# A change to a kernel

A Trainium2 kernel in raw Bass. Each change is traced through the code before it is run; then its result is given, and at the end why.

## The inputs

From the reference program:

~~~python
kernel_name = 'mk_adaln_d1_jaxref_r4_2ade34'
~~~

The reference program's inputs, by name, type and shape:

~~~text
L0_attn_x: float32 [2, 2048, 256]
L0_attn_qkv_w: float32 [768, 256]
L0_attn_out_w: float32 [256, 256]
L0_attn_hex_w: float32 [6, 256]
L0_attn_hamming_lambda_logit: float32 []
L0_attn_q6_w: float32 [6, 256]
L0_attn_transforms: float32 [7, 6, 6]
L0_attn_transform_weights: float32 [16, 7]
L0_attn_scale_logit: float32 []
L0_attn_sips_alpha: float32 [1]
L0_attn_sips_beta: float32 [1]
L0_ffn_rw1: float32 [256, 1024]
L0_ffn_rb1: float32 [1024]
L0_ffn_rw2: float32 [1024, 8]
L0_ffn_rb2: float32 [8]
L0_ffn_w1: float32 [8, 256, 1024]
L0_ffn_b1: float32 [8, 1024]
L0_ffn_w2: float32 [8, 1024, 256]
L0_ffn_b2: float32 [8, 256]
L0_c: float32 [2, 256]
L0_wmod: float32 [256, 1536]
~~~

## The kernel

This version passes the check below. Parts that the changes do not touch are left out, as marked.

~~~python
from contextlib import ExitStack
import concourse.bass as bass
from concourse import mybir
ACT = mybir.ActivationFunctionType
ALU = mybir.AluOpType
F32 = mybir.dt.float32
F32R = mybir.dt.float32r
U32 = mybir.dt.uint32
AX_X = mybir.AxisListType.X
ds = bass.ds
P = 128
B, T, D, H, HD, NT, HEX = 2, 2048, 256, 16, 16, 7, 6
NTOK = B * T
HID, E, TOPK = 1024, 8, 2
KC = D // P
BLK = 512
TPB = BLK // P
NBLK = T // BLK
NTILE = NTOK // P
HG = 4
NG = H // HG
NIT = B * NG
ROWS = 64
HROWS = 2 * HEX
BIAS_ROWS = 4 * HROWS + 2
VW = 32
SAFE = 60.0
EPS = 1e-5
NET = -(-(NTOK * TOPK // P + E) // 2) * 2
ROWS_E = NET * P
REGION = NTOK + P
VOID = E * REGION
PAY = D + 4
DIFF_PROB, SECOND_PROB, FIRST_EXPERT, TOKEN = range(D, PAY)
LW = 32
N_RBLK = B * NBLK
# ... lines 37 to 41 left out
STEPS = [step for qb in range(NBLK) for step in
         [(qb, [(kt, 0, 0, BLK)]) for kt in range(TPB * qb)] + diagonal_steps(qb)]
NSTEP = len(STEPS)
LAST_OF = {qb: max(s for s, (q, _) in enumerate(STEPS) if q == qb) for qb in range(NBLK)}
FIRST_OF = {qb: min(s for s, (q, _) in enumerate(STEPS) if q == qb) for qb in range(NBLK)}
LAST_USE = {c: max(s for s, (_, pieces) in enumerate(STEPS) if any(piece[0] // TPB == c for piece in pieces))
            for c in range(NBLK)}
DIAG = [s for s, (qb, pieces) in enumerate(STEPS) if pieces[0][0] >= TPB * qb]
PE_LEAD = 3
DVE_LEAD = 2
NBUF = 4
assert NSTEP % NBUF == 0
def first_column(step):
    return min(column for _, column, _, _ in STEPS[step][1])
def build(nc, a, out):
# ... lines 57 to 66 stand in the diff
    with ExitStack() as ctx:
        modrow = ctx.enter_context(nc.sbuf_tensor("modrow", [P, B * 6 * D], F32))
        ident = ctx.enter_context(nc.sbuf_tensor("ident", [P, P], F32))
        scal = ctx.enter_context(nc.sbuf_tensor("scal", [P, 16], F32))
        with ExitStack() as c2:
            x_sb = c2.enter_context(nc.sbuf_tensor("x_sb", [P, NTILE * D], F32))
            stats = c2.enter_context(nc.sbuf_tensor("stats", [P, NTILE * 2], F32))
            rstd = c2.enter_context(nc.sbuf_tensor("rstd", [P, NTILE], F32))
            lattice = c2.enter_context(nc.sbuf_tensor("lattice", [HEX, H * HEX], F32))
            stage_modulation(nc, a, modrow, ident, scal, x_sb, stats, rstd, lattice)
            stage_projection(nc, a, dram, modrow, ident, scal, x_sb, lattice)
        stage_attention(nc, dram, scal)
        sb = lambda scope, n, shape, dt=F32: scope.enter_context(nc.sbuf_tensor(n, shape, dt))
        tile_expert = sb(ctx, "tile_expert", [P, NET], U32)
        expert_f = sb(ctx, "expert_f", [P, NET])
        tile_row = sb(ctx, "tile_row", [P, NET], U32)
# ... lines 83 to 89 stand in the diff
            stats2 = sb(c2, "stats2", [P, NTILE * 2])
            rstd2 = sb(c2, "rstd2", [P, NTILE])
            stage_output(nc, a, dram, modrow, ident, rows_sb, stats2, rstd2, token_f, blank, out)
            stage_router(nc, a, dram, modrow, ident, rows_sb, stats2, rstd2, token_f, routed, scattered, w1,
                         w1_in, out)
# ... lines 95 to 102 stand in the diff
    with ExitStack() as ctx:
        sb = lambda n, s, dt=F32: ctx.enter_context(nc.sbuf_tensor(n, s, dt))
        sem = lambda n: ctx.enter_context(nc.semaphore(n))
        wmod = sb("wmod", [P, KC, 6 * D])
        c_t = sb("c_t", [P, KC, B])
        c_silu = sb("c_silu", [P, KC, B])
        c_wide = sb("c_wide", [P, KC, B, P])
# ... lines 110 to 114 left out
        trans = sb("trans", [HEX, NT, HEX])
        tw = sb("tw", [HEX, H, NT])
        tw_max = sb("tw_max", [HEX, H])
        tw_sum = sb("tw_sum", [HEX, H])
        lat_term = sb("lat_term", [HEX, H, HEX])
        mod_ps = ctx.enter_context(nc.psum_tensor("mod_ps", [P, B * 6 * D], F32))
# ... lines 121 to 128 left out
        block = ctx.enter_context(nc.Block())
# ... lines 130 to 134 left out
        def _(sp):
            sp.dma_start(c_t[:, :, :], a["c_t"].rearrange("(k p) b -> p k b", p=P)).then_inc(c_in, 16)
            sp.dma_start(ident[:, :], a["ident"]).then_inc(small_in, 16)
            sp.dma_start(scal[:, 0:4], a["scalars"].partition_broadcast(P)).then_inc(small_in, 16)
            sp.dma_start(trans[:, :, :], a["transforms"]).then_inc(small_in, 16)
            sp.dma_start(tw[:, :, :].rearrange("p h t -> p (h t)"),
                         a["transform_weights"].partition_broadcast(HEX)).then_inc(small_in, 16)
# ... lines 142 to 161 left out
        def _(pe):
            pe.wait_ge(w_in, 16)
            pe.wait_ge(wide_done, 1)
            for b in range(B):
# ... lines 166 to 172 left out
        def _(dve):
# ... lines 174 to 179 left out
            dve.tensor_copy(c_wide[:, :, :, :],
                            c_silu[:, :, :].rearrange("p k (b o) -> p k b o", o=1).broadcast_to([P, KC, B, P])
# ... lines 182 to 200 left out
            then_wait(dve.tensor_scalar(tw_sum[:, :], tw_sum[:, :], scal[0:HEX, LAT_SCALE:LAT_SCALE + 1], None,
# ... lines 202 to 205 left out
            lat3 = lattice[:, :].rearrange("p (h e) -> p h e", e=HEX)
            for t in range(NT):
                dst = lat3 if t == 0 else lat_term[:, :, :]
                then_wait(dve.tensor_tensor(dst, trans[:, t:t + 1, :].broadcast_to([HEX, H, HEX]),
                                            tw[:, :, t:t + 1].broadcast_to([HEX, H, HEX]), ALU.mult))
# ... lines 211 to 227 left out
            for b in range(B):
                for part in range(6):
                    cols = slice((b * 6 + part) * D, (b * 6 + part + 1) * D)
                    if part % 3 == 0:
                        dve.tensor_copy(modrow[:, cols], mod_ps[:, cols])
                    elif part % 3 == 1:
                        dve.tensor_scalar(modrow[:, cols], mod_ps[:, cols], 1.0, None, ALU.add)
                    else:
                        then_wait(dve.tensor_copy(gate[:, :], mod_ps[:, cols]))
# ... lines 237 to 239 left out
                        then_wait(dve.tensor_scalar(gate_sign[:, :], mod_ps[:, cols], 0.0, 2.0,
                                                    ALU.is_ge, ALU.mult))
                        then_wait(dve.scalar_tensor_tensor(modrow[:, cols], gate_sign[:, :], -1.0,
                                                           gate_abs[:, :], ALU.add, ALU.mult))
def stage_projection(nc, a, dram, modrow, ident, scal, x_sb, lattice):
    with ExitStack() as ctx:
        sb = lambda n, s, dt=F32: ctx.enter_context(nc.sbuf_tensor(n, s, dt))
        ps = lambda n, s: ctx.enter_context(nc.psum_tensor(n, s, F32))
        sem = lambda n: ctx.enter_context(nc.semaphore(n))
        wqkv = sb("wqkv", [P, KC, 3 * D])
        wcode = sb("wcode", [P, KC, HROWS])
        head_sum = sb("head_sum", [H * HEX, H])
        soft_sum = sb("soft_sum", [HROWS, H])
# ... lines 253 to 255 left out
        qk_hi = sb("qk_hi", [P, 4, BLK], F32R)
        qk_lo = sb("qk_lo", [P, 4, BLK], F32R)
        code = sb("code", [HROWS, BLK])
        w_hi = sb("w_hi", [HROWS, BLK], F32R)
        w_lo = sb("w_lo", [HROWS, BLK], F32R)
        soft = sb("soft", [HROWS, BLK])
        s_hi = sb("s_hi", [HROWS, BLK], F32R)
        s_lo = sb("s_lo", [HROWS, BLK], F32R)
        soft_abs = sb("soft_abs", [HROWS, BLK])
        l_hi = sb("l_hi", [H * HEX, BLK], F32R)
        l_lo = sb("l_lo", [H * HEX, BLK], F32R)
        lat_abs = sb("lat_abs", [H * HEX, BLK])
        guard = sb("guard", [H, BLK])
        g_hi = sb("g_hi", [H, BLK], F32R)
        g_lo = sb("g_lo", [H, BLK], F32R)
        v_st = sb("v_st", [P, TPB, H, VW])
# ... lines 272 to 280 left out
        code_ready, hi_ready, lo_ready, v_ready, lat_act, soft_ready, soft_abs_ready = (
            sem("code_ready"), sem("hi_ready"), sem("lo_ready"), sem("v_ready"), sem("lat_act"),
            sem("soft_ready"), sem("soft_abs_ready"))
        w_ready, s_ready, lat_ready, guard_step, g_ready = (
            sem("w_ready"), sem("s_ready"), sem("lat_ready"), sem("guard_step"), sem("g_ready"))
# ... lines 286 to 296 stand in the diff
                sp.sem_inc(s, ST_0)
            sp.dma_start(wcode[:, :, :], a["code_wt"].rearrange("(k p) n -> p k n", p=P)).then_inc(w_in, 16)
            sp.dma_start(wqkv[:, :, :], a["qkv_wt"].rearrange("(k p) n -> p k n", p=P)).then_inc(w_in, 16)
            sp.dma_start(head_sum[:, :], a["head_sum"]).then_inc(w_in, 16)
            sp.dma_start(soft_sum[:, :], a["soft_sum"]).then_inc(w_in, 16)
            with sp.Fori(0, B) as b, sp.Fori(0, NBLK) as c:
# ... lines 303 to 339 stand in the diff
        @block.gpsimd
        def _(pool):
            pool.sem_inc(h_ready, H_0)
            with pool.Fori(0, B) as b, pool.Fori(0, NBLK) as c:
                for t in range(TPB):
# ... lines 345 to 347 left out
                    pool.tensor_tensor(xm[:, :], x_sb[:, ds(tile * D, D)], modrow[:, ds(b * (6 * D) + D, D)],
# ... lines 349 to 352 left out
                    pool.tensor_tensor(h[:, t, :], xm[:, :], modrow[:, ds(b * (6 * D), D)],
                                       ALU.add).then_inc(h_ready, 1)
        @block.tensor
        def _(pe):
# ... lines 357 to 359 left out
            with pe.Fori(0, B * NBLK) as i:
                pe.wait_ge(v_ready, i + V_0)
                for t in range(TPB):
                    pe.wait_ge(h_ready, i * TPB + (t + 1 + H_0))
                    for k in range(KC):
                        tr = pe.transpose(tv_ps[:, k * BLK + t * P:k * BLK + (t + 1) * P],
                                          h[:, t, k * P:(k + 1) * P], ident[:, :])
# ... lines 367 to 369 left out
                for k in range(KC):
                    mm = pe.matmul(code_ps[0:HROWS, :], wcode[:, k, :], h_t[:, k, :],
# ... lines 372 to 381 left out
                pe.matmul(lat_ps[0:H * HEX, :], lattice[:, :], code[0:HEX, :],
# ... lines 383 to 390 left out
                pe.matmul(code_ps[0:H, :], head_sum[:, :], lat_abs[:, :], start=True, stop=False)
                pe.matmul(code_ps[0:H, :], soft_sum[:, :], soft_abs[:, :], start=False, stop=True
                          ).then_inc(guard_mm, 1)
        @block.scalar
        def _(act):
            act.sem_inc(soft_abs_ready, SABS_0)
            with act.Fori(0, B * NBLK) as i:
# ... lines 398 to 401 left out
                act.activation(code[:, :], code_ps[0:HROWS, :], ACT.Tanh).then_inc(code_ready, 1)
                for m in range(4):
                    act.wait_ge(qk_mm, i * 4 + (m + 1))
                    act.wait_ge(st_qk[m], i * (16 * N_QK) + ST_0)
                    act.activation(qk_hi[:, m, :], qk_ps[:, m * BLK:(m + 1) * BLK], ACT.Copy,
# ... lines 407 to 410 left out
                act.activation(soft_abs[:, :], soft[:, :], ACT.Abs).then_inc(soft_abs_ready, 1)
                act.wait_ge(lat_mm, i + 1)
                act.activation(lat_abs[:, :], lat_ps[0:H * HEX, :], ACT.Abs)
                act.wait_ge(st_l, i * (16 * N_L) + ST_0)
                act.activation(l_hi[:, :], lat_ps[0:H * HEX, :], ACT.Copy).then_inc(lat_act, 1)
        @block.vector
        def _(dve):
# ... lines 418 to 420 left out
            dve.memset(v_st[:, :, :, HD:VW], 1.0).then_inc(v_ready, V_0)
            with dve.Fori(0, B * NBLK) as i:
                dve.wait_ge(code_ready, i + 1)
                dve.wait_ge(st_w, i * (16 * N_W) + ST_0)
                dve.tensor_copy(w_hi[:, :], code[:, :]).then_inc(w_ready, 1)
                dve.wait_ge(soft_abs_ready, i + SABS_0)
                dve.tensor_scalar(soft[:, :], code[:, :], scal[0:HROWS, HALF_LAM:HALF_LAM + 1], None,
                                  ALU.mult).then_inc(soft_ready, 1)
                dve.wait_ge(w_ready, i * 2 + 1)
                dve.tensor_tensor(w_lo[:, :], code[:, :], w_hi[:, :].bitcast(F32), ALU.subtract
                                  ).then_inc(w_ready, 1)
                dve.wait_ge(soft_ready, i + 1)
                dve.wait_ge(st_s, i * (16 * N_S) + ST_0)
                dve.tensor_copy(s_hi[:, :], soft[:, :]).then_inc(s_ready, 1)
                dve.wait_ge(s_ready, i * 2 + 1)
                dve.tensor_tensor(s_lo[:, :], soft[:, :], s_hi[:, :].bitcast(F32), ALU.subtract
                                  ).then_inc(s_ready, 1)
                for m in range(4):
                    dve.wait_ge(hi_ready, i * 4 + (m + 1))
                    dve.scalar_tensor_tensor(qk_lo[:, m, :], qk_ps[:, m * BLK:(m + 1) * BLK],
                                             scal[:, INV_BETA:INV_BETA + 1] if m < 2 else 1.0,
                                             qk_hi[:, m, :].bitcast(F32), ALU.mult, ALU.subtract
                                             ).then_inc(lo_ready, 1)
                dve.wait_ge(lat_act, i + 1)
                dve.tensor_tensor(l_lo[:, :], lat_ps[0:H * HEX, :], l_hi[:, :].bitcast(F32), ALU.subtract
                                  ).then_inc(lat_ready, 1)
                dve.wait_ge(v_mm, i + 1)
                dve.wait_ge(st_v, i * (16 * N_V) + ST_0)
                dve.tensor_copy(v_st[:, :, :, 0:HD],
                                tv_ps[:, :].rearrange("p (t h d) -> p t h d", t=TPB, h=H)).then_inc(v_ready, 1)
                dve.wait_ge(guard_mm, i + (GMM_0 + 1))
                dve.tensor_scalar(guard[:, :], code_ps[0:H, :], -1.0, scal[0:H, ROOM:ROOM + 1],
                                  ALU.mult, ALU.add).then_inc(guard_step, 1)
                dve.wait_ge(guard_step, i * 2 + (GUARD_0 + 1))
                dve.wait_ge(st_g, i * (16 * N_G) + ST_0)
# ... lines 456 to 459 left out
def stage_attention(nc, dram, scal):
    with ExitStack() as ctx:
        sb = lambda n, s, dt=F32: ctx.enter_context(nc.sbuf_tensor(n, s, dt))
        ps = lambda n, s: ctx.enter_context(nc.psum_tensor(n, s, F32))
        sem = lambda n: ctx.enter_context(nc.semaphore(n))
        k_st = sb("k_st", [P, HG // 2, T], F32R)
        q_mv = sb("q_mv", [P, HG, T], F32R)
        w_st = sb("w_st", [P, T], F32R)
        u_mv = sb("u_mv", [P, HG, T], F32R)
        v_sb = sb("v_sb", [P, T // P, HG * VW])
        probs = sb("probs", [P, NBUF, HG, BLK])
        o_sb = sb("o_sb", [P, 2, BLK])
        raw_ps = ps("raw_ps", [P, HG, BLK])
        bil_ps = ps("bil_ps", [P, 2, BLK])
        o_ps = ps("o_ps", [P, BLK])
        pad_ready, zeroed, waited = sem("pad_ready"), sem("zeroed"), sem("a_waited")
        loaded = [sem(f"loaded{c}") for c in range(NBLK)]
        raw_mm, bil_mm, pv_mm = sem("raw_mm"), sem("bil_mm"), sem("pv_mm")
        tanh_ready, sum_ready, exp_ready, mask_ready = (
            sem("tanh_ready"), sem("sum_ready"), sem("exp_ready2"), sem("mask_ready"))
# ... lines 480 to 501 stand in the diff
                         ).then_inc(loaded[c], 16)
        def store_out(sp, it, qb):
            sp.wait_ge(o_ready, it * NBLK + (O_0 + qb + 1))
            sp.dma_start(dram["o_t"][ds(it * P, P), qb * BLK:(qb + 1) * BLK],
                         o_sb[:, qb % 2, :]).then_inc(o_stored[qb % 2], 16)
# ... lines 507 to 526 left out
        def _(pool):
            for c in range(NBLK):
                for mv in (q_mv, u_mv):
                    pool.memset(mv[:, :, c * BLK:(c + 1) * BLK].bitcast(U32), 0).then_inc(zeroed, 1)
            with pool.Fori(0, NIT) as it:
                for s in DIAG:
                    pool.wait_ge(exp_ready, it * NSTEP + (s + 1))
                    pool.sem_inc(waited, 1)
                    for _, column, _, _ in STEPS[s][1]:
                        tri = probs[:, s % NBUF, :, column:column + P]
                        mask = pool.affine_select(out=tri, in_=tri, compare_op=ALU.is_ge, fill=0.0, base=0,
                                                  pattern=[[0, HG], [1, P]], channel_multiplier=-1)
                    mask.then_inc(mask_ready, 1)
        @block.tensor
        def _(pe):
            pe.sem_inc(pv_mm, PV_0)
            def raw_scores(it, s):
                qb, pieces = STEPS[s]
                if s == FIRST_OF[qb]:
                    pe.wait_ge(loaded[qb], it * (16 * N_LOADS) + 16 * N_LOADS)
                pe.wait_ge(tanh_ready, it * NSTEP + (s + TANH_0))
                for kt, column, query, width in pieces:
                    for hd in range(HG):
                        mm = pe.matmul(raw_ps[:, hd, column:column + width],
                                       k_st[:, hd // 2, kt * P:(kt + 1) * P],
                                       q_mv[:, hd, qb * BLK + query:qb * BLK + query + width],
                                       start=True, stop=True)
                mm.then_inc(raw_mm, 1)
            def bilinear(it, s, heads):
                qb, pieces = STEPS[s]
                for hd in heads:
                    pe.wait_ge(sum_ready, it * (HG * NSTEP) + (HG * s + hd - 1 + SUM_0))
                    for kt, column, query, width in pieces:
                        mm = pe.matmul(bil_ps[:, hd % 2, column:column + width], w_st[:, kt * P:(kt + 1) * P],
                                       u_mv[:, hd, qb * BLK + query:qb * BLK + query + width],
                                       start=True, stop=True)
                    mm.then_inc(bil_mm, 1)
            def weighted_values(it, s):
# ... lines 565 to 567 left out
                else:
                    pe.wait_ge(exp_ready, it * NSTEP + (s + 1))
                if s == FIRST_OF[qb]:
                    pe.wait_ge(o_ready, it * NBLK + (qb + O_0))
                for kt, column, query, width in pieces:
                    for hd in range(HG):
# ... lines 574 to 577 left out
                mm.then_inc(pv_mm, 1)
# ... lines 579 to 598 left out
        def _(act):
            act.sem_inc(tanh_ready, TANH_0)
            def tanh(it, s):
                first = first_column(s)
                act.wait_ge(raw_mm, it * NSTEP + (s + 1))
                act.wait_ge(pv_mm, it * NSTEP + (PV_0 + s + 1 - NBUF))
                act.activation(probs[:, s % NBUF, :, first:BLK], raw_ps[:, :, first:BLK], ACT.Tanh
                               ).then_inc(tanh_ready, 1)
            def exp(it, s):
                first = first_column(s)
                act.wait_ge(sum_ready, it * (HG * NSTEP) + (HG * (s + 1) + SUM_0))
# ... lines 610 to 623 left out
        def _(dve):
            dve.memset(w_st[0:ROWS, :].bitcast(F32), 1.0).then_inc(pad_ready, 1)
            dve.memset(w_st[ROWS:P, :].bitcast(F32), 0.0).then_inc(pad_ready, 1)
            dve.sem_inc(sum_ready, SUM_0)
            dve.sem_inc(o_ready, O_0)
            def score_sums(it, s):
                first = first_column(s)
                dve.wait_ge(tanh_ready, it * NSTEP + (s + 1 + TANH_0))
                for hd in range(HG):
                    dve.wait_ge(bil_mm, it * (HG * NSTEP) + (HG * s + hd + 1))
# ... lines 634 to 637 left out
            def evacuate(it, qb):
                dve.wait_ge(pv_mm, it * NSTEP + (PV_0 + LAST_OF[qb] + 1))
# ... lines 640 to 664 left out
def stage_output(nc, a, dram, modrow, ident, rows_sb, stats2, rstd2, token_f, blank, out):
    with ExitStack() as ctx:
        sb = lambda n, s, dt=F32: ctx.enter_context(nc.sbuf_tensor(n, s, dt))
        ps = lambda n, s: ctx.enter_context(nc.psum_tensor(n, s, F32))
        sem = lambda n: ctx.enter_context(nc.semaphore(n))
# ... lines 670 to 690 left out
        def _(sp):
            ov = dram["o_t"].rearrange("(z g p) t -> z p g t", g=NG, p=P)
            def load(m, u, active):
                if active(0):
                    sp.wait_ge(o_tr_mm, m + (OTR_0 - OB + 1))
                    sp.sem_inc(waited, 1)
                    src = ov[ds(m // (NBLK * TPB), 1), :, :, ds(m % (NBLK * TPB) * P, P)]
                    sp.dma_start(o_t[:, u % OB, :, :], src.rearrange("z p g t -> (z p) g t")
                                 ).then_inc(o_in[u % OB], 16)
# ... lines 700 to 705 left out
            sp.dma_start(dram["x_rows"][VOID:VOID + P, :], blank[:, :]).then_inc(blank_stored, 16)
            sp.dma_start(out[NTOK:NTOK + P, :], blank[:, 0:D]).then_inc(blank_stored, 16)
# ... lines 708 to 758 left out
        def _(dve):
            dve.sem_inc(attn_ready, ATTN_0)
            dve.sem_inc(gated_ready, GATED_0)
            dve.memset(blank[:, :], 0.0).then_inc(blank_ready, 1)
            dve.wait_ge(x_in, 32)
            dve.wait_ge(blank_ready, 1)
            dve.tensor_copy(blank[:, TOKEN:PAY], token_f[:, NTILE:NTILE + 1]).then_inc(blank_ready, 1)
            def step(m, u, active):
                if active(0):
                    heads = o_tr_ps[:, u % 2, :].rearrange("p (h v) -> p h v", v=VW)
# ... lines 769 to 771 left out
                    dve.reciprocal(rden[:, :], heads[:, :, HD]).then_inc(rden_ready, 1)
# ... lines 773 to 782 left out
                if active(3):
                    n = m - 3
                    dve.wait_ge(x1_ready, n + (X1_0 + 1))
                    dve.bn_stats(bn[:, ds(n * 6, 6)], rows_sb[:, ds(n * PAY, D)]).then_inc(stats_ready, 1)
# ... lines 787 to 798 left out
def stage_router(nc, a, dram, modrow, ident, rows_sb, stats2, rstd2, token_f, routed, scattered, w1, w1_in,
                 out):
    with ExitStack() as ctx:
        sb = lambda n, s, dt=F32: ctx.enter_context(nc.sbuf_tensor(n, s, dt))
        ps = lambda n, s: ctx.enter_context(nc.psum_tensor(n, s, F32))
        sem = lambda n: ctx.enter_context(nc.semaphore(n))
# ... lines 805 to 812 left out
        before = sb("r_before", [P, P])
# ... lines 814 to 831 left out
        row = sb("r_row", [P, TPB, E])
# ... lines 833 to 860 left out
        def _(sp):
# ... lines 862 to 874 left out
            for e in range(E):
                sp.dma_start(w1v[:, e], a["w1"][e].rearrange("(k p) n -> p k n", p=P)).then_inc(w1_in, 16)
        @block.tensor
        def _(pe):
            def step(m, u, active):
                if active(4):
                    pe.wait_ge(log_ready, m - 4 + (LOG_0 + 1))
                    pe.transpose(lgt_ps[:, 0:P], log_sb[:, :], ident[:, :]).then_inc(lgt_mm, 1)
# ... lines 883 to 947 left out
        def _(pool):
            for n in range(N_RBLK):
                pool.wait_ge(h2_kept, n + 1 + H2K_0)
                pool.wait_ge(place_ready, n + 1 + PL_0)
                for t in range(TPB):
                    for s in range(TOPK):
                        tile = n * TPB + t
                        j = tile * TOPK + s
                        pool.indirect_dma_start(dram["x_rows"],
                                                bass.IndirectOffsetOnAxis(ap=place[:, j:j + 1], axis=0),
                                                rows_sb[:, tile * PAY:(tile + 1) * PAY], None).then_inc(scattered, 16)
        @block.vector
        def _(dve):
            def place_rows(n):
# ... lines 962 to 977 left out
                rows = block_rows(n)
                dve.tensor_copy(rows[:, :, DIFF_PROB], prob_diff[:, :])
                dve.tensor_scalar(rows[:, :, SECOND_PROB], prob_diff[:, :], -0.5, 0.5, ALU.mult, ALU.add)
                dve.tensor_copy(rows[:, :, FIRST_EXPERT], index_f[:, :, 0])
                dve.wait_ge(row_step, n * N_ROW + 4)
                dve.tensor_copy(place[:, ds(n * SLOTS, SLOTS)], place_f[:, :]).then_inc(place_ready, 1)
            def choose(n):
                dve.wait_ge(lgt_mm, n + 1)
                dve.tensor_tensor(logits[:, :, :], lgt_ps[:, 0:P].rearrange("p (t e) -> p t e", e=LW)[:, :, 0:E],
                                  rb2[:, :].rearrange("p (o e) -> p o e", o=1).broadcast_to([P, TPB, E]),
# ... lines 988 to 1001 left out
                dve.tensor_tensor(hot[:, :, :, :].rearrange("p t s e -> p (t s) e"),
                                  index_f[:, :, :].rearrange("p t (s o) -> p (t s) o", o=1
                                                             ).broadcast_to([P, SLOTS, E]),
                                  expert_iota[:, :].rearrange("p (o e) -> p o e", o=1).broadcast_to([P, SLOTS, E]),
# ... lines 1006 to 1013 left out
            def normalise(m, u):
                dve.wait_ge(tr_mm, m + (TR_0 - 1))
                dve.wait_ge(h2_kept, m + (H2K_0 - 1))
                for t in range(TPB):
                    tile = m * TPB + t
                    mod = m // NBLK * (6 * D)
                    dve.tensor_scalar(xn[:, 0, :], rows_sb[:, ds(tile * PAY, D)], rstd2[:, ds(tile, 1)],
                                      stats2[:, ds(tile * 2, 1)], ALU.mult, ALU.add).then_inc(ln_step, 1)
                    dve.wait_ge(ln_step, tile * 2 + 1)
                    dve.wait_ge(h2_ready, tile + H2_0)
                    dve.tensor_tensor(xn[:, 1, :], xn[:, 0, :], modrow[:, ds(mod + 4 * D, D)],
                                      ALU.mult).then_inc(ln_step, 1)
                    dve.wait_ge(ln_step, tile * 2 + 2)
                    dve.tensor_tensor(h2_blk[:, u % 2, t, :], xn[:, 1, :], modrow[:, ds(mod + 3 * D, D)],
# ... lines 1028 to 1054 left out
            dve.wait_ge(seen_ready, 1)
            dve.wait_ge(w_in, 128)
            dve.tensor_copy(rw1_hi[:, :], rw1[:, :]).then_inc(rw1_split, 1)
            dve.wait_ge(rw1_split, 1)
            dve.tensor_tensor(rw1_lo[:, :], rw1[:, :], rw1_hi[:, :].bitcast(F32), ALU.subtract
                              ).then_inc(rw1_split, 1)
# ... lines 1061 to 1067 stand in the diff
        all_ones = sb("all_ones", [P, P])
        tile_first = sb("tile_first", [P, NET])
        count = sb("count", [P, E])
        count_i = sb("count_i", [P, E], U32)
        padded = sb("padded", [P, E])
        start = sb("start", [P, 2, E])
# ... lines 1074 to 1078 left out
        tot_ps = ctx.enter_context(nc.psum_tensor("tot_ps", [P, BLK], F32))
        c_in, sums_mm, pads_ready, chain = sem("dc_in"), sem("sums_mm"), sem("pads_ready"), sem("dispatch_chain")
        block = ctx.enter_context(nc.Block())
        @block.sync
        def _(sp):
# ... lines 1084 to 1090 stand in the diff
            sp.dma_start(b2[:, :], a["b2"].partition_broadcast(P)).then_inc(w2_in, 16)
        @block.tensor
        def _(pe):
            pe.wait_ge(c_in, 48)
            pe.matmul(tot_ps[:, 0:E], all_ones[:, :], routed[:, :], start=True, stop=True).then_inc(sums_mm, 1)
        @block.vector
        def _(dve):
# ... lines 1098 to 1102 left out
            wide = lambda ap, shape: ap.broadcast_to(shape)
# ... lines 1104 to 1106 left out
            then_wait(dve.tensor_scalar(count[:, :], tot_ps[:, 0:E], float(P - 1), None, ALU.add))
            then_wait(dve.tensor_copy(count_i[:, :], count[:, :]))
# ... lines 1109 to 1112 left out
            side = 0
            for d in (1, 2, 4):
                dve.tensor_copy(start[:, 1 - side, 0:d], start[:, side, 0:d])
                then_wait(dve.tensor_tensor(start[:, 1 - side, d:], start[:, side, d:],
                                            start[:, side, 0:E - d], ALU.add))
                side = 1 - side
            ends = start[:, side, :]
# ... lines 1120 to 1123 left out
            then_wait(dve.tensor_reduce(expert_f[:, :], passed[:, :, :], AX_X, ALU.add))
            then_wait(dve.tensor_scalar(expert_f[:, :], expert_f[:, :], float(E - 1), None, ALU.min))
            dve.tensor_copy(tile_expert[:, :], expert_f[:, :])
# ... lines 1127 to 1131 left out
            then_wait(dve.tensor_tensor(row_f[:, :], row_f[:, :], tile_first[:, :], ALU.add))
            dve.tensor_scalar(tile_row[:, :], row_f[:, :], float(VOID), None, ALU.min)
        @block.gpsimd
        def _(pool):
            pool.wait_ge(pads_ready, 1)
            for e in range(E):
# ... lines 1138 to 1144 stand in the diff
        ps = lambda n, s: ctx.enter_context(nc.psum_tensor(n, s, F32))
        sem = lambda n: ctx.enter_context(nc.semaphore(n))
        HC = HID // P
        rows = sb("rows", [P, 2, PAY])
        TR = 4
        late = sb("late", [P, TR])
# ... lines 1151 to 1170 left out
        block = ctx.enter_context(nc.Block())
        XTR_0, RT_0, FC1_0, HID_0, HTR_0, HT_0, FC2_0, YS_0, Y_0, META_0, FREE_0 = 2, 1, 2, 1, 2, 1, 2, 1, TR, 2, TR
        @block.sync
        def _(sp):
            def step(m, u, active):
                if active(0):
                    sp.wait_ge(x_tr_mm, m + (XTR_0 - 1))
                    sp.wait_ge(meta_ready, m + (META_0 - 1))
                    row = sp.value_load(tile_row[0:1, ds(m, 1)], min_val=0, max_val=VOID)
                    sp.dma_start(rows[:, u % 2, :], dram["x_rows"][ds(row, P), :]).then_inc(rows_in[u % 2], 16)
# ... lines 1181 to 1194 left out
        def _(pe):
# ... lines 1196 to 1199 left out
            pe.wait_ge(w1_in, 16 * E)
            def expert_of(n):
                return pe.value_load(tile_expert[0:1, ds(n, 1)], min_val=0, max_val=E - 1)
            def step(m, u, active):
                if active(0):
                    pe.wait_ge(rows_in[u % 2], (m // 2) * 16 + 16)
                    pe.wait_ge(rows_t_ready, m + RT_0)
                    for k in range(KC):
                        tr = pe.transpose(x_tr_ps[:, k * P:(k + 1) * P], rows[:, u % 2, k * P:(k + 1) * P],
                                          ident[:, :])
                    tr.then_inc(x_tr_mm, 1)
                if active(1):
# ... lines 1212 to 1215 left out
                    for half in range(HID // BLK):
                        for k in range(KC):
                            mm = pe.matmul(fc1_ps[:, half * BLK:(half + 1) * BLK], rows_t[:, p, k * P:(k + 1) * P],
                                           w1[:, ds(e * (KC * HID) + (k * HID + half * BLK), BLK)],
                                           start=(k == 0), stop=(k == KC - 1))
                    mm.then_inc(fc1_mm, 1)
                if active(2):
                    n, p = m - 2, u % 2
                    pe.wait_ge(hid_ready, n + (HID_0 + 1))
                    pe.wait_ge(hid_t_ready, n + HT_0)
                    for hc in range(HC):
                        tr = pe.transpose(h_tr_ps[:, hc * P:(hc + 1) * P], hid[:, p, hc * P:(hc + 1) * P],
                                          ident[:, :])
                    tr.then_inc(h_tr_mm, 1)
                if active(3):
# ... lines 1231 to 1237 stand in the diff
                        mm = pe.matmul(fc2_ps[:, 0:D], hid_t[:, p, hc * P:(hc + 1) * P],
                                       w2[:, ds(e * (HC * D) + hc * D, D)], start=(hc == 0), stop=(hc == HC - 1))
                    mm.then_inc(fc2_mm, 1)
            skewed(pe, NET, 3, 2, step)
# ... lines 1242 to 1248 stand in the diff
                    act.wait_ge(h_tr_mm, n + (HTR_0 + 1))
                    act.wait_ge(fc2_mm, n + (FC2_0 - 1))
                    e = act.value_load(tile_expert[0:1, ds(n, 1)], min_val=0, max_val=E - 1)
                    for hc in range(HC):
                        cols = slice(hc * P, (hc + 1) * P)
                        silu = act.activation(hid_t[:, p, cols], h_tr_ps[:, cols], ACT.Silu,
                                              bias=b1[:, ds(e * HC + hc, 1)])
# ... lines 1256 to 1258 left out
        def _(dve):
# ... lines 1260 to 1264 left out
            gates = [modrow[:, (6 * b + 5) * D:(6 * b + 6) * D] for b in range(B)]
            dve.tensor_tensor(gates[1], gates[1], gates[0], ALU.subtract).then_inc(gate_diff_ready, 1)
            dve.wait_ge(gate_diff_ready, 1)
            def expert_of(n):
                return dve.value_load(tile_expert[0:1, ds(n, 1)], min_val=0, max_val=E - 1)
            def step(m, u, active):
# ... lines 1271 to 1279 left out
                if active(3):
# ... lines 1281 to 1287 left out
                    dve.tensor_tensor(y[:, p, :], fc2_ps[:, 0:D], b2[:, ds(e * D, D)], ALU.add
# ... lines 1289 to 1293 left out
                if active(0):
                    k = u % TR
                    col = lambda c: rows[:, u % 2, c:c + 1]
# ... lines 1297 to 1300 left out
                    dve.tensor_scalar(late[:, k:k + 1], col(TOKEN), float(T), None, ALU.is_ge)
                    dve.tensor_copy(token[:, k:k + 1], col(TOKEN))
                    dve.tensor_scalar(share[:, 0, k:k + 1], col(FIRST_EXPERT), expert_f[:, ds(m, 1)],
# ... lines 1304 to 1308 left out
INPUTS = ["x", "c_t", "wmod", "ident", "scalars", "transforms", "transform_weights", "qkv_wt", "code_wt",
          "head_sum", "soft_sum", "out_wt", "rw1", "rw2", "rb1_cols", "rb2", "before", "ones", "iota",
          "region_base", "pad_base", "token_rows",
          "w1", "w2", "b1_cols", "b2"]
def kernel(**inputs):
# ... lines 1314 to 1320 left out
    given = {
        "x": flat(arr("attn_x").reshape(NTOK, D)),
        "c_t": flat(arr("c").T),
# ... lines 1324 to 1326 left out
        "transform_weights": flat(arr("attn_transform_weights").reshape(H * NT)),
# ... lines 1328 to 1355 left out
~~~

## The check

Each version is built for the chip and then run in the instruction-level simulator with its race detector on. The run must end, and the outputs must be finite and agree with the reference within bounds. A version can fail by a data race, a semaphore race, a deadlock, NaN or inf, wrong values, a read of memory that it has not written, or a refusal by the build. The simulator fills memory that was never written with NaN and refuses most reads of bytes that still belong to an earlier tile. The race detector takes semaphore waits and drains, with what follows from them, as order. Queue order serves between TensorE's matmuls and transposes, except in the row-tile case below; on another engine it does not order a compute instruction's write after an earlier compute instruction's read, whatever the distance. It also counts as data races, when nothing orders them, two engines on one PSUM bank and 32-partition quadrant, reads included; two matmuls from different row tiles of one tiling mode into one bank and quadrant; and two Pool instructions in which different Q7 cores both read or both write the same 16 partitions, the cores being counted from each operand's start partition. A wait on an engine's compute instruction covers its earlier compute instructions. Most reads of SBUF or PSUM bytes last written under another tensor's name are refused, padding included.

## Change 1, to the kernel above

~~~diff
--- before.py
+++ after.py
@@ -57,10 +57,12 @@
     dram = {}
     def scratch(name, shape, dt=F32):
         dram[name] = nc.dram_tensor(name, shape, dt, kind="Internal").ap()
-    scratch("q_split", (B * H * ROWS, T))
-    scratch("k_split", (B * H * ROWS, T))
-    scratch("u_split", (B * H * ROWS, T))
-    scratch("w_split", (B * ROWS, T))
+    scratch("q_split", (B * H * 2 * HD, T))
+    scratch("k_split", (B * H * 2 * HD, T))
+    scratch("lat_split", (B * H * 4 * HEX, T))
+    scratch("soft_split", (B * 4 * HEX, T))
+    scratch("code_split", (B * 2 * 4 * HEX, T))
+    scratch("guard_split", (B * H * 2, T))
     scratch("v_rows", (B * T, H * VW))
     scratch("o_t", (NIT * P, T))
     scratch("x_rows", (VOID + P, PAY))
@@ -83,7 +85,8 @@
         token_f = sb(ctx, "token_f", [P, NTILE + 1])
         blank = sb(ctx, "blank", [P, PAY])
         routed = sb(ctx, "routed", [P, E])
-        scattered, w1_in, w2_in = (ctx.enter_context(nc.semaphore(n)) for n in ("scattered", "w1_in", "w2_in"))
+        scattered, w1_in, b1_in, w2_in = (
+            ctx.enter_context(nc.semaphore(n)) for n in ("scattered", "w1_in", "b1_in", "w2_in"))
         rows_sb = sb(ctx, "rows_sb", [P, NTILE * PAY])
         w1 = sb(ctx, "w1", [P, E * KC * HID])
         with ExitStack() as c2:
@@ -95,8 +98,8 @@
         w2 = sb(ctx, "w2", [P, E * HID // P * D])
         b2 = sb(ctx, "b2", [P, E * D])
         b1 = sb(ctx, "b1", [P, E * HID // P])
-        stage_dispatch(nc, a, dram, routed, tile_expert, expert_f, tile_row, blank, scattered, w2, b1, b2, w2_in)
-        stage_experts(nc, a, dram, modrow, ident, tile_expert, expert_f, tile_row, w1, w2, b1, b2, w1_in, w2_in,
+        stage_dispatch(nc, a, dram, routed, tile_expert, expert_f, tile_row, blank, scattered, w2, b1, b2, b1_in, w2_in)
+        stage_experts(nc, a, dram, modrow, ident, tile_expert, expert_f, tile_row, w1, w2, b1, b2, w1_in, b1_in, w2_in,
                       out)
 HAM, SCALE, ALPHA, BETA, SIG_HAM, SIG_SCALE, HALF_LAM, LAT_SCALE, INV_BETA, ROOM = range(10)
 def stage_modulation(nc, a, modrow, ident, scal, x_sb, stats, rstd, lattice):
@@ -286,11 +289,11 @@
         st_qk = [sem(f"st_qk{m}") for m in range(4)]
         st_w, st_s, st_l, st_g, st_v = sem("st_w"), sem("st_s"), sem("st_l"), sem("st_g"), sem("st_v")
         block = ctx.enter_context(nc.Block())
-        N_QK, N_W, N_S, N_L, N_G, N_V = 4, 2, 4, 4, 2, 1
+        N_QK, N_W, N_S, N_L, N_G, N_V = 2, 4, 4, 4, 2, 1
         ST_0, TRANS_0, LO_0, LAT_0, V_0, GUARD_0, GMM_0, SABS_0, H_0 = 16, TPB, 4, 1, 1, 2, 1, 1, 1
-        def split_rows(name, r0, count, b, c):
-            view = dram[name].rearrange("(z h r) t -> z h r t", h=H, r=ROWS)
-            return view[ds(b, 1), :, r0:r0 + count, ds(c * BLK, BLK)].rearrange("z h r t -> (z h) r t")
+        def part_rows(name, sides, parts, n, side, part, b, c):
+            view = dram[name].rearrange("(z h q r) t -> z h q r t", h=sides, q=parts, r=n)
+            return view[ds(b, 1), side, part, :, ds(c * BLK, BLK)].rearrange("z h r t -> (z h) r t")
         @block.sync
         def _(sp):
             for s in st_qk + [st_w, st_s, st_l, st_g, st_v]:
@@ -303,37 +306,31 @@
                 i = b * NBLK + c
                 cols = ds(c * BLK, BLK)
                 sp.wait_ge(w_ready, i * 2 + 2)
-                wv = dram["w_split"].rearrange("(z r) t -> z r t", r=ROWS)[ds(b, 1), 0:4 * HROWS, cols]
-                wv = wv.rearrange("z (q s r) t -> s (z r) q t", s=2, r=HROWS)
-                for side, src in enumerate((w_hi, w_lo)):
-                    sp.dma_start(wv[side], src[:, :].bitcast(F32).rearrange("r (o t) -> r o t", o=1
-                                                                            ).broadcast_to([HROWS, 2, BLK])
-                                 ).then_inc(st_w, 16)
+                for part in range(4):
+                    sp.dma_start(part_rows("code_split", 2, 4, HEX, slice(0, 2), part, b, c),
+                                 (w_hi, w_lo, w_lo, w_hi)[part][:, :].bitcast(F32)).then_inc(st_w, 16)
                 sp.wait_ge(s_ready, i * 2 + 2)
                 for part in range(4):
-                    dst = split_rows("u_split", part * HROWS + HEX, HEX, b, c).rearrange("h r t -> r h t")
-                    src = (s_hi, s_lo)[part // 2][HEX:HROWS, :].bitcast(F32)
-                    sp.dma_start(dst, src.rearrange("r (o t) -> r o t", o=1).broadcast_to([HEX, H, BLK])
-                                 ).then_inc(st_s, 16)
+                    sp.dma_start(part_rows("soft_split", 1, 4, HEX, slice(0, 1), part, b, c),
+                                 (s_hi, s_lo)[part % 2][HEX:HROWS, :].bitcast(F32)).then_inc(st_s, 16)
                 for m in range(4):
                     sp.wait_ge(lo_ready, i * 4 + (LO_0 + m + 1))
                     sp.sem_inc(waited, 1)
-                    for part in range(4):
-                        hi_part = part // 2 == 0 if m < 2 else part % 2 == 0
-                        dst = split_rows("q_split" if m < 2 else "k_split", part * HD, HD, b, c)
-                        sp.dma_start(dst[(m % 2) * 8:(m % 2) * 8 + 8],
-                                     (qk_hi if hi_part else qk_lo)[:, m, :].bitcast(F32)).then_inc(st_qk[m], 16)
+                    for part, src in enumerate((qk_hi, qk_lo)):
+                        sp.dma_start(part_rows("q_split" if m < 2 else "k_split", H, 2, HD,
+                                               slice((m % 2) * 8, (m % 2) * 8 + 8), part, b, c),
+                                     src[:, m, :].bitcast(F32)).then_inc(st_qk[m], 16)
                 sp.wait_ge(lat_ready, i + (LAT_0 + 1))
                 for part in range(4):
-                    sp.dma_start(split_rows("u_split", part * HROWS, HEX, b, c),
-                                 (l_hi, l_lo)[part // 2][:, :].bitcast(F32)).then_inc(st_l, 16)
+                    sp.dma_start(part_rows("lat_split", H, 4, HEX, slice(0, H), part, b, c),
+                                 (l_hi, l_lo)[part % 2][:, :].bitcast(F32)).then_inc(st_l, 16)
                 sp.wait_ge(v_ready, i + (V_0 + 1))
                 sp.dma_start(dram["v_rows"][ds(i * BLK, BLK), :].rearrange("(n p) v -> p n v", p=P),
                              v_st[:, :, :, :].rearrange("p t h v -> p t (h v)")).then_inc(st_v, 16)
                 sp.wait_ge(g_ready, i + 1)
                 for part, src in enumerate((g_hi, g_lo)):
-                    dst = split_rows("u_split", 4 * HROWS + part, 1, b, c).rearrange("h r t -> (h r) t")
-                    sp.dma_start(dst, src[:, :].bitcast(F32)).then_inc(st_g, 16)
+                    dst = part_rows("guard_split", H, 2, 1, slice(0, H), part, b, c)
+                    sp.dma_start(dst.rearrange("h r t -> (h r) t"), src[:, :].bitcast(F32)).then_inc(st_g, 16)
             for s, n in [(s, N_QK) for s in st_qk] + [
                     (st_w, N_W), (st_s, N_S), (st_l, N_L), (st_g, N_G), (st_v, N_V)]:
                 sp.wait_ge(s, ST_0 + 16 * n * B * NBLK)
@@ -480,22 +477,28 @@
         o_ready = sem("o_ready")
         o_stored = [sem(f"o_stored{p}") for p in range(2)]
         block = ctx.enter_context(nc.Block())
-        N_LOADS = 1 + 2 + 2 + 1
+        N_LOADS = 6 + 4 + 3 + 1 + 1
         PV_0, TANH_0, SUM_0, O_0, ST_0 = NSTEP, 1, 2, 1, 16
         def load_block(sp, it, c):
             cols = slice(c * BLK, (c + 1) * BLK)
-            rows = lambda name: dram[name][ds(it * (HG * ROWS), HG * ROWS), cols]
-            sp.wait_ge(pv_mm, it * NSTEP + (PV_0 - NSTEP + LAST_USE[c] + 1))
-            sp.dma_start(k_st[:, :, cols].bitcast(F32),
-                         rows("k_split").rearrange("(j p) t -> p j t", p=P)).then_inc(loaded[c], 16)
-            q_rows = rows("q_split").rearrange("(j z r) t -> z r j t", z=2, r=ROWS)
+            load = lambda dst, src: sp.dma_start(dst.bitcast(F32), src).then_inc(loaded[c], 16)
+            heads = lambda name, n: dram[name][ds(it * (HG * n), HG * n), cols]
+            k_rows = heads("k_split", 2 * HD).rearrange("(j z s r) t -> z s r j t", z=2, s=2, r=HD)
+            q_rows = heads("q_split", 2 * HD).rearrange("(j z r) t -> z r j t", z=2, r=2 * HD)
+            k_both = heads("k_split", 2 * HD).rearrange("(j z r) t -> z r j t", z=2, r=2 * HD)
             for z in range(2):
-                sp.dma_start(q_mv[z * ROWS:(z + 1) * ROWS, z::2, cols].bitcast(F32), q_rows[z]
-                             ).then_inc(loaded[c], 16)
-            u_rows = rows("u_split").rearrange("(j r) t -> r j t", r=ROWS)
-            sp.dma_start(u_mv[0:BIAS_ROWS, :, cols].bitcast(F32), u_rows[0:BIAS_ROWS]).then_inc(loaded[c], 16)
-            sp.dma_start(w_st[0:4 * HROWS, cols].bitcast(F32),
-                         dram["w_split"][ds(it // NG * ROWS, 4 * HROWS), cols]).then_inc(loaded[c], 16)
+                row = z * ROWS
+                load(k_st[row:row + 2 * HD, :, cols], k_both[z])
+                load(k_st[row + 2 * HD:row + 3 * HD, :, cols], k_rows[z, 1])
+                load(k_st[row + 3 * HD:row + 4 * HD, :, cols], k_rows[z, 0])
+                for half in range(2):
+                    load(q_mv[row + half * 2 * HD:row + (half + 1) * 2 * HD, z::2, cols], q_rows[z])
+            n = 4 * HEX
+            load(u_mv[0:n, :, cols], heads("lat_split", n).rearrange("(j r) t -> r j t", r=n))
+            soft = dram["soft_split"][ds(it // NG * n, n), cols]
+            load(u_mv[n:2 * n, :, cols], soft.rearrange("r (o t) -> r o t", o=1).broadcast_to([n, HG, BLK]))
+            load(u_mv[2 * n:BIAS_ROWS, :, cols], heads("guard_split", 2).rearrange("(j r) t -> r j t", r=2))
+            load(w_st[0:2 * n, cols], dram["code_split"][ds(it // NG * (2 * n), 2 * n), cols])
             sp.dma_start(v_sb[:, c * TPB:(c + 1) * TPB, :],
                          dram["v_rows"][ds(it // NG * T + c * BLK, BLK), ds(it % NG * (HG * VW), HG * VW)
                                         ].rearrange("(n p) v -> p n v", p=P)
@@ -1061,7 +1064,7 @@
             skewed(dve, N_RBLK, 5, 2, step)
             dve.wait_ge(rank_step, N_RBLK * N_RANK)
             dve.tensor_copy(routed[:, :], seen[:, TPB, :])
-def stage_dispatch(nc, a, dram, routed, tile_expert, expert_f, tile_row, blank, scattered, w2, b1, b2, w2_in):
+def stage_dispatch(nc, a, dram, routed, tile_expert, expert_f, tile_row, blank, scattered, w2, b1, b2, b1_in, w2_in):
     with ExitStack() as ctx:
         sb = lambda n, s, dt=F32: ctx.enter_context(nc.sbuf_tensor(n, s, dt))
         sem = lambda n: ctx.enter_context(nc.semaphore(n))
@@ -1084,7 +1087,7 @@
             sp.dma_start(all_ones[:, :], a["ones"]).then_inc(c_in, 16)
             sp.dma_start(tile_first[:, :], a["iota"].partition_broadcast(P)).then_inc(c_in, 16)
             sp.dma_start(pad_base[:, :], a["pad_base"]).then_inc(c_in, 16)
-            sp.dma_start(b1[:, :], a["b1_cols"]).then_inc(w2_in, 16)
+            sp.dma_start(b1[:, :], a["b1_cols"]).then_inc(b1_in, 16)
             w2v = w2[:, :].rearrange("p (e c n) -> p e c n", e=E, c=HID // P)
             for e in range(E):
                 sp.dma_start(w2v[:, e], a["w2"][e].rearrange("(c p) n -> p c n", p=P)).then_inc(w2_in, 16)
@@ -1138,7 +1141,7 @@
                 pool.indirect_dma_start(dram["x_rows"], bass.IndirectOffsetOnAxis(ap=pad_row[:, e:e + 1], axis=0),
                                         blank[:, :], None).then_inc(scattered, 16)
             pool.wait_ge(scattered, 16 * (NTILE * TOPK + E))
-def stage_experts(nc, a, dram, modrow, ident, tile_expert, expert_f, tile_row, w1, w2, b1, b2, w1_in, w2_in,
+def stage_experts(nc, a, dram, modrow, ident, tile_expert, expert_f, tile_row, w1, w2, b1, b2, w1_in, b1_in, w2_in,
                   out):
     with ExitStack() as ctx:
         sb = lambda n, s, dt=F32: ctx.enter_context(nc.sbuf_tensor(n, s, dt))
@@ -1231,7 +1234,7 @@
                     n, p = m - 3, (u - 3) % 2
                     e = expert_of(n)
                     if isinstance(n, int) and n == 0:
-                        pe.wait_ge(w2_in, 16 * (E + 2))
+                        pe.wait_ge(w2_in, 16 * (E + 1))
                     pe.wait_ge(hid_t_ready, n + (HT_0 + 1))
                     pe.wait_ge(y_sum_ready, n + YS_0)
                     for hc in range(HC):
@@ -1242,7 +1245,7 @@
         @block.scalar
         def _(act):
             act.sem_inc(hid_t_ready, HT_0)
-            act.wait_ge(w2_in, 16 * (E + 2))
+            act.wait_ge(b1_in, 16)
             def step(m, u, active):
                 if active(2):
                     n, p = m - 2, u % 2
~~~

### Trace

1. Hunks in order.
- Scratch: `u_split` and `w_split` become `lat_split`, `soft_split`, `code_split` and `guard_split`; `q_split` and `k_split` shrink to 32 rows a head.
- `b1_in` is created and passed to both later stages.
- Projection constants: `N_QK` 4 to 2, `N_W` 2 to 4; `split_rows` becomes `part_rows`.
- Projection SP loop: new destinations and part orders for all stores except v.
- `load_block`: `N_LOADS` 6 to 15, fifteen loads per block, and one `sp.wait_ge(pv_mm, ...)` line is deleted.
- `stage_dispatch`: the b1 load increments `b1_in` instead of `w2_in`.
- `stage_experts`: PE waits `w2_in` at 16·(E+1), and ACT waits `b1_in` at 16.

2. Do the scratch shapes fit `part_rows`? `q_split` has 2·16·32 = 1024 rows; with h=16, q=2, r=16, z=2. `lat_split` has 768 rows = 2·16·4·6. `soft_split` has 48 = 2·1·4·6. `code_split` has 96 = 2·2·4·6. `guard_split` has 64 = 2·16·2·1. Each factors exactly. An integer `part` drops one dimension, leaving z h r t, and z has size 1.

3. Element counts of the stores. Code: destination [2,6,512], source [12,512]. Soft: [1,6,512] from rows 6 to 11 of `s_hi` or `s_lo`. Qk: [8,16,512] from [128,512]. Lat: [16,6,512] from [96,512]. Guard: [16,512] from [16,512]. All pairs carry equal element counts in the same order.

4. Store counts against waits. Code makes four DMAs a trip and `N_W` is 4. Each `st_qk[m]` gets two and `N_QK` is 2. Soft four, lat four, guard two, v one. At i=0, `st_w` is waited at 16, met by `sp.sem_inc(s, ST_0)`. At i=1 it is 80 = 16+64; at i=7 it is 464, and the final wait is 528. Each value needs every DMA of the earlier trips, so the several increments in flight on one semaphore cannot meet it early. The staging buffers are protected.

5. Does the bilinear product keep all four cross terms? `u_mv` rows 0 to 23 hold lat hi, lo, hi, lo (`part % 2`), and rows 24 to 47 soft hi, lo, hi, lo. `code_split` for one batch is 48 rows: side 0 in parts hi, lo, lo, hi, then side 1 likewise. Pairing by row gives hi·hi, lo·lo, hi·lo, lo·hi for each side. Code rows 0 to 5 meet lat and rows 6 to 11 meet soft. Guard sits on rows 48 and 49, where `w_st[0:ROWS]` keeps its ones. Numerically this is the old sum in another row order.

6. The q·k product. For z=0 `k_st` rows 0 to 31 come from `k_both[0]` (hi, lo), 32 to 47 from `k_rows[0, 1]` (lo), 48 to 63 from `k_rows[0, 0]` (hi). `q_mv` gets hi, lo, hi, lo from two halves. The same four terms result. `heads("k_split", 32)` is 128 rows: j=2, z=2, r=32, so head 2j+z lands at partition base 64z, slot j; the matmul reads `k_st[:, hd // 2, ...]`, and `q_mv[..., z::2, cols]` picks heads z and z+2. The shapes [32,2,512] and [16,2,512] match on both sides.

7. Is every scratch row that is read also written? Loads take 32 rows a head of q and k, 24 of lat, 2 of guard, and 24 soft and 48 code rows a batch. All parts are stored, and the projection ends with waits on `ST_0 + 16 * n * B * NBLK`. No NaN row is left.

8. Count in `load_block`: k 3·2 = 6, q 2·2 = 4, lat, soft and guard 3, w 1, v 1, total 15. `N_LOADS = 6 + 4 + 3 + 1 + 1` agrees, and PE waits `it * (16 * N_LOADS) + 16 * N_LOADS`, that is 240, then 480, up to 1920.

9. The deleted wait: `sp.wait_ge(pv_mm, it * NSTEP + (PV_0 - NSTEP + LAST_USE[c] + 1))`. PE adds `PV_0` = NSTEP first, so at it=0 the wait was free. At it=1 it demanded NSTEP + LAST_USE[c] + 1, meaning the weighted values of iteration 0 are done through the last step that uses key block c. That ordered the overwriting of `k_st[:, :, cols]`, `w_st`, `v_sb`, `q_mv` and `u_mv` behind PE's reads. The new body starts directly with `load(...)` and nothing in it waits.

10. Could something else order it? The printed SP waits in this stage are those in `store_out`: `o_ready` at it·4 + 1 + qb + 1. DVE raises that after `pv_mm` of `LAST_OF[qb]`. Only `store_out(it, 3)` would cover every reader, because key block 0 is still read at qb=3 (kt 0 to 3 in `range(TPB * qb)`), and block 3 through the last steps. If next-iteration loads come before that store, block 0 is rewritten while PE reads it. The calling loop, lines 507 to 526, is left out and unchanged by the diff, so the wait has not moved there. The per-block `LAST_USE[c]` bound has a purpose only if loads run ahead of the last store; that is an inference from the printed definition.

11. Take that case at it=1, c=0. After, say, the store of qb=2, SP issues fifteen DMAs into the block-0 columns. PE in iteration 0 may be in qb=3, step kt=0, reading `k_st[:, hd // 2, 0:128]` and `v_sb`. The `loaded` semaphores order the load before PE, never PE's earlier reads before the load. The Trainium skill says engines run in parallel and synchronise only through semaphores, so this is an unordered write after read. A middle trip (it=4) is the same.

12. A side effect: increments of `loaded[3]` for it=1 might begin before PE has met 240 for it=0, when the load runs that far ahead. This would be a semaphore race, depending on the same unseen order; the memory conflict is the more direct fault.

13. The b1 semaphore. `b1_in` gets 16 from one DMA, and ACT waits 16 before the `bias=b1[...]` read. `w2_in` now totals 16·8 for w2 plus 16 for b2 = 144 = 16·(E+1), matching PE. DVE's b2 read combines with `fc2_ps`, which PE writes after its `w2_in` wait; the DVE wait lines themselves are left out. Any unseen wait at 16·(E+2) would hang, but none is printed.

14. Weighing. Layout, counts and cross terms all close. The standing fault is the lost guard on reloading the attention operands, and the only escape is a calling loop that issues every load after the previous iteration's last store. The forecast is a data race between SP's block loads and TensorE reads from the previous iteration, with a semaphore race behind it in likelihood.

Verdict before the run: it fails with a data race (chance of passing: 13 in 100).

### Result

The version failed with a data race.

~~~text
RaceCondition: Single-core race (core 0)
WRITE(k_st) without proper synchronization with prior op READ(k_st) which is PE instruction #556, but this WRITE is only synchronized with PE instructions through #552. The current op is SDMA packets on HWDGE queue of SP (qSPDynamicHW) engines 0,1,2,3,4,5,6,7,8,9,10,11,12,13,14,15 (#261 on engine 0).
Prior Instruction I-1980 :  PE Matmult out=[dt.float32@raw_ps_set+512:[[2048, 128], [1, 512]]] in=[dt.float32r@q_mv_set+3584:[[8192, 128], [1, 512]], dt.float32r@k_st_set+384:[[4096, 128], [1, 128]]] start_tensor_calc=True stop_tensor_calc=True tile_size=(128, 128) tile_position=(0, 0) 
Current Instruction I-933 :  SP DMACopy out=[dt.float32@k_st_set:[[4096, 32], [2048, 2], [1, 512]], R64[SP_bcreg0_lo:SP_bcreg0_hi]] in=[dt.float32@k_split_set:R[SP_tmp_931][[2048, 32], [131072, 2], [1, 512]], R64[SP_bcreg0_lo:SP_bcreg0_hi]] queue=qSPDynamicHW mode=Copy oob_is_err=True cce_op=AluOpType.bypass single_packet=False ant_dge_precooked=True  update:S[loaded0]+=16
~~~

## Trying a fix

Step 9 found this fault. The message's write is the 32-partition, two-slot load of `k_st` by `load(k_st[row:row + 2 * HD, :, cols], k_both[z])`, counted on `loaded0`; the read is PE's #556, ordered only through #552. The deleted `pv_mm` wait in `load_block` must return before the first load.

~~~diff
--- before.py
+++ after.py
@@ -483,4 +483,5 @@
             cols = slice(c * BLK, (c + 1) * BLK)
             load = lambda dst, src: sp.dma_start(dst.bitcast(F32), src).then_inc(loaded[c], 16)
+            sp.wait_ge(pv_mm, it * NSTEP + (PV_0 - NSTEP + LAST_USE[c] + 1))
             heads = lambda name, n: dram[name][ds(it * (HG * n), HG * n), cols]
             k_rows = heads("k_split", 2 * HD).rearrange("(j z s r) t -> z s r j t", z=2, s=2, r=HD)
~~~

At it=1 the wait demands the weighted values of iteration 0 through `LAST_USE[c]`, which follow PE's reads of key block `c`, so all fifteen loads come after them; at it=0 `PV_0` meets it at once. The threshold is the one of the passing kernel and no count changes. What remains is a fault hidden behind this one: the split layout, `N_LOADS` of 15, or an unprinted `w2_in` wait in DVE. The trace's counts close, so passing is likely. Chance of passing: 83 in 100.

The patched version passed the check.

The run confirms that the restored wait removes the race and that the split layout and its counts pass; the patched version was not run on a chip. The patch cures the fault and keeps the new scratch layout, the fifteen loads and `b1_in`. It gives up the unsafe overlap of a block's reload with its last readers, which the kernel before the change did not allow either. The forecast's doubt about DVE's `w2_in` wait was a guess at left-out lines; the run ended.

## Why change 1 failed

The deciding rule, from the Trainium skill's page on the architecture, is that engines run in parallel and only semaphores order them. Before the change the `pv_mm` wait protected these loads: at it=1 it needs NSTEP + LAST_USE[c] + 1, reached only after the weighted values of the last step that uses block c. A chip could be harmed too: keys can be overwritten while a matmul reads them (not run).

The trace in hindsight. The forecast was right. Step 9 decided it, by finding the deleted `pv_mm` wait and its value at it=1. Step 1 overstates, since the guard stores keep their part order, hi then lo. Steps 10 to 12 rested on the left-out calling loop, and the purpose of `LAST_USE[c]` was inferred there; the result settles that the loop does not order the loads behind the last readers. Step 11's example picks the wrong read of `k_st`: the message's read is at `k_st_set+384` and `q_mv_set+3584`, that is kt=3 at qb=3, and the write is ordered through #552, which is after the raw scores of kt=0. Step 12's semaphore race on `loaded` was not reported. The patched version does not have it: the restored wait for `LAST_USE[c]` comes after PE's `loaded[qb]` wait at `FIRST_OF[c]`. Step 13's doubt about an unseen wait at 16·(E+2) is settled too, because the patched version changes only `load_block` in the attention stage and its run ends.

To carry over. When a load routine for reused SBUF buffers is rewritten, check for each buffer it overwrites that some wait still orders the load after the last reader of the previous trip; the "loaded" semaphore orders only the opposite direction.
